# Final layer's scale, relu, residual add and output stores overlapped with the last aggregation

A Trainium2 kernel in raw Bass, reviewed for correctness before it was run.

## The reference

~~~python
import numpy as np
import jax
import jax.numpy as jnp
def _softmax(x, axis=-1):
    return jax.nn.softmax(x, axis=axis)
def _gelu(x):
    return jax.nn.gelu(x, approximate=True)
def _silu(x):
    return jax.nn.silu(x)
def _sigmoid(x):
    return jax.nn.sigmoid(x)
def _layernorm(x, axis=-1, eps=1e-05):
    m = jnp.mean(x, axis=axis, keepdims=True)
    v = jnp.var(x, axis=axis, keepdims=True)
    return (x - m) / jnp.sqrt(v + eps)
def _scatter_add(tgt, idx, src, axis=0):
    return tgt.at[idx].add(src)
def _segment_sum(src, seg, n):
    return jax.ops.segment_sum(src, seg, n)
kernel_name = 'mk_gnn_preln_d2_gnn_r8_27dfb2'
def setup_inputs(seed: int=0):
    np.random.seed(seed)
    _w = jnp.asarray
    def _rec_inputs():
        import jax
        import jax.numpy as jnp
        _gk = jax.random.key(seed)
        x = -0.0002117 + 1 * jax.random.normal(jax.random.fold_in(_gk, 1), (6250, 512), jnp.float32)
        src = jax.random.randint(jax.random.fold_in(_gk, 2), (100000,), 0, 6250, jnp.int32)
        dst = jnp.minimum((6250 * jax.random.uniform(jax.random.fold_in(_gk, 3), (100000,)) ** 2.0).astype(jnp.int32), 49999)
        _o = jnp.argsort(dst, stable=True)
        src = src[_o]
        dst = dst[_o]
        return (x, src, dst)
    x, src, dst = _rec_inputs()
    def _L0_gnn_setup():
        import jax, jax.numpy as jnp
        import numpy as np
        N = 6250
        E = 50000
        IN_FEATS = 512
        HEADS = 8
        OUT_FEATS = 64
        NEG_SLOPE = 0.2
        key = jax.random.key(seed)
        ks = jax.random.split(key, 12)
        HF = HEADS * OUT_FEATS
        s = 1.0 / np.sqrt(IN_FEATS)
        inp = {'feat': jax.random.normal(ks[0], (N, IN_FEATS), dtype=jnp.float32), 'src': jax.random.randint(ks[1], (E,), 0, N, dtype=jnp.int32), 'dst': jax.random.randint(ks[2], (E,), 0, N, dtype=jnp.int32), 'W_src': jax.random.normal(ks[3], (IN_FEATS, HF), dtype=jnp.float32) * s, 'b_src': jax.random.normal(ks[4], (HF,), dtype=jnp.float32) * 0.01, 'W_dst': jax.random.normal(ks[5], (IN_FEATS, HF), dtype=jnp.float32) * s, 'b_dst': jax.random.normal(ks[6], (HF,), dtype=jnp.float32) * 0.01, 'W_val': jax.random.normal(ks[7], (IN_FEATS, HF), dtype=jnp.float32) * s, 'b_val': jax.random.normal(ks[8], (HF,), dtype=jnp.float32) * 0.01, 'attn_l': jax.random.normal(ks[9], (HEADS, OUT_FEATS), dtype=jnp.float32) * 0.1, 'attn_r': jax.random.normal(ks[10], (HEADS, OUT_FEATS), dtype=jnp.float32) * 0.1}
        return inp
    _L0_gnn_all = _L0_gnn_setup()
    _L0_gnn_in = {k: v for k, v in _L0_gnn_all.items() if k in ('W_src', 'b_src', 'W_dst', 'b_dst', 'W_val', 'b_val', 'attn_l', 'attn_r')}
    del _L0_gnn_all
    def _L1_gnn_setup():
        import jax, jax.numpy as jnp
        import numpy as np
        N_NODES = 6250
        N_EDGES = 50000
        D = 512
        SELF_LOOP_W = 2.0
        def _gcn_layer(x, W, b, src, dst, n_nodes):
            h = x @ W
            ones = jnp.ones(src.shape[0], dtype=h.dtype)
            deg = jax.ops.segment_sum(ones, dst, num_segments=n_nodes) + SELF_LOOP_W
            dinv = jnp.where(deg > 0, jax.lax.rsqrt(deg), 0.0)
            norm = dinv[src] * dinv[dst]
            msgs = h[src] * norm[:, None]
            agg = jax.ops.segment_sum(msgs, dst, num_segments=n_nodes)
            agg = agg + h * (SELF_LOOP_W * dinv * dinv)[:, None]
            return agg + b
        key = jax.random.key(seed)
        k0, k1, k2, k3 = jax.random.split(key, 4)
        t_rep = jax.random.normal(k0, (N_NODES, D), dtype=jnp.float32)
        edge_index = jax.random.randint(k1, (2, N_EDGES), 0, N_NODES, dtype=jnp.int64)
        W1 = jax.random.normal(k2, (D, D), dtype=jnp.float32) / np.sqrt(D).astype(np.float32)
        b1 = jnp.zeros((D,), jnp.float32)
        W2 = jax.random.normal(k3, (D, D), dtype=jnp.float32) / np.sqrt(D).astype(np.float32)
        b2 = jnp.zeros((D,), jnp.float32)
        return {'t_rep': t_rep, 'edge_index': edge_index, 'W1': W1, 'b1': b1, 'W2': W2, 'b2': b2}
    _L1_gnn_all = _L1_gnn_setup()
    _L1_gnn_in = {k: v for k, v in _L1_gnn_all.items() if k in ('W1', 'b1', 'W2', 'b2')}
    del _L1_gnn_all
    return {'x': x, 'src': src, 'dst': dst, 'L0_gnn_W_src': _L0_gnn_in['W_src'], 'L0_gnn_b_src': _L0_gnn_in['b_src'], 'L0_gnn_W_dst': _L0_gnn_in['W_dst'], 'L0_gnn_b_dst': _L0_gnn_in['b_dst'], 'L0_gnn_W_val': _L0_gnn_in['W_val'], 'L0_gnn_b_val': _L0_gnn_in['b_val'], 'L0_gnn_attn_l': _L0_gnn_in['attn_l'], 'L0_gnn_attn_r': _L0_gnn_in['attn_r'], 'L1_gnn_W1': _L1_gnn_in['W1'], 'L1_gnn_b1': _L1_gnn_in['b1'], 'L1_gnn_W2': _L1_gnn_in['W2'], 'L1_gnn_b2': _L1_gnn_in['b2']}
def reference(x, src, dst, L0_gnn_W_src, L0_gnn_b_src, L0_gnn_W_dst, L0_gnn_b_dst, L0_gnn_W_val, L0_gnn_b_val, L0_gnn_attn_l, L0_gnn_attn_r, L1_gnn_W1, L1_gnn_b1, L1_gnn_W2, L1_gnn_b2):
    import jax
    import jax.numpy as jnp
    def _L0_gnn_ref(feat, src, dst, W_src, b_src, W_dst, b_dst, W_val, b_val, attn_l, attn_r):
        import jax, jax.numpy as jnp
        import numpy as np
        N = 6250
        E = 50000
        IN_FEATS = 512
        HEADS = 8
        OUT_FEATS = 64
        NEG_SLOPE = 0.2
        feat_src = (feat @ W_src + b_src).reshape(N, HEADS, OUT_FEATS)
        feat_dst = (feat @ W_dst + b_dst).reshape(N, HEADS, OUT_FEATS)
        feat_v = (feat @ W_val + b_val).reshape(N, HEADS, OUT_FEATS)
        el = jnp.einsum('nhf,hf->nh', feat_src, attn_l)
        er = jnp.einsum('nhf,hf->nh', feat_dst, attn_r)
        e = el[src] + er[dst]
        e = jnp.where(e >= 0, e, NEG_SLOPE * e)
        e_max = jax.ops.segment_max(e, dst, num_segments=N)
        e_max = jnp.where(jnp.isfinite(e_max), e_max, 0.0)
        exp_e = jnp.exp(e - e_max[dst])
        denom = jax.ops.segment_sum(exp_e, dst, num_segments=N)
        a = exp_e / jnp.maximum(denom[dst], 1e-16)
        msg = feat_v[src] * a[:, :, None]
        rst = jax.ops.segment_sum(msg, dst, num_segments=N)
        return rst.reshape(N, HEADS * OUT_FEATS)
    def _L1_gnn_ref(t_rep, edge_index, W1, b1, W2, b2):
        import jax, jax.numpy as jnp
        import numpy as np
        N_NODES = 6250
        N_EDGES = 50000
        D = 512
        SELF_LOOP_W = 2.0
        def _gcn_layer(x, W, b, src, dst, n_nodes):
            h = x @ W
            ones = jnp.ones(src.shape[0], dtype=h.dtype)
            deg = jax.ops.segment_sum(ones, dst, num_segments=n_nodes) + SELF_LOOP_W
            dinv = jnp.where(deg > 0, jax.lax.rsqrt(deg), 0.0)
            norm = dinv[src] * dinv[dst]
            msgs = h[src] * norm[:, None]
            agg = jax.ops.segment_sum(msgs, dst, num_segments=n_nodes)
            agg = agg + h * (SELF_LOOP_W * dinv * dinv)[:, None]
            return agg + b
        src, dst = (edge_index[0], edge_index[1])
        x = _gcn_layer(t_rep, W1, b1, src, dst, N_NODES)
        x = jax.nn.relu(x)
        x = _gcn_layer(x, W2, b2, src, dst, N_NODES)
        x = jax.nn.relu(x)
        return x
    edge_index = jnp.stack([src, dst])
    h = jnp.maximum(_layernorm(x, axis=-1), 0.0)
    x = x + _L0_gnn_ref(h, src, dst, L0_gnn_W_src, L0_gnn_b_src, L0_gnn_W_dst, L0_gnn_b_dst, L0_gnn_W_val, L0_gnn_b_val, L0_gnn_attn_l, L0_gnn_attn_r)
    h = jnp.maximum(_layernorm(x, axis=-1), 0.0)
    x = x + _L1_gnn_ref(h, edge_index, L1_gnn_W1, L1_gnn_b1, L1_gnn_W2, L1_gnn_b2)
    return x
_drawn_inputs = setup_inputs
def setup_inputs(seed=0):
    import zlib
    import numpy as np
    out = dict(_drawn_inputs(seed))
    spreads = {'L1_gnn_b1': (0.0, 0.1), 'L1_gnn_b2': (0.0, 0.1)}
    factors = {'L0_gnn_b_src': 8.0,
     'L0_gnn_W_dst': 2.978,
     'L0_gnn_b_dst': 8.0,
     'L0_gnn_b_val': 6.481,
     'L0_gnn_attn_r': 2.827}
    for name, (base, spread) in spreads.items():
        noise = np.random.default_rng([zlib.crc32(name.encode()), seed]).standard_normal(out[name].shape)
        drawn = base * np.exp(spread * noise) if base else spread * noise
        out[name] = jnp.asarray(drawn.astype(out[name].dtype))
    for name, factor in factors.items():
        out[name] = (out[name] * factor).astype(out[name].dtype)
    return out
~~~

## The kernel before

This version passed the check below.

Parts that the change does not touch are left out, as marked.

~~~python
import numpy as np
import concourse.bass as bass
from concourse import mybir
from contextlib import ExitStack
F32 = mybir.dt.float32
BF16 = mybir.dt.bfloat16
F16 = mybir.dt.float16
I32 = mybir.dt.int32
ALU = mybir.AluOpType
ACT = mybir.ActivationFunctionType
AX = mybir.AxisListType
ds = bass.ds
P = 128
N, E, D, H = 6250, 100000, 512, 8
F = D // H
KC = D // P
TILES = -(-N // P)
NP = TILES * P
LAST = N - (TILES - 1) * P
J = -(-E // P)
EP = J * P
SLOTS = 8
BANKS = 4
AW = D + H
# ... lines 25 to 32 left out
        self.blocks = -(-self.steps // P)
CUT = Cut(2)
CHUNK_BLOCKS = -(-J // P)
UNITS = J // 2
RING = (6, 8)
SIXTH = -(-2 ** 16 // 6)
GE = CUT.edges
GROUPS = CUT.groups
SP = CUT.steps
XL = 8
OS = 8
EARLY_X1 = 20
LATE_X1 = 16
ENDS = 16
LAG = 2
OFFS = 8
WORD = 1023
MSGS = 3
PAIRS = 3
WB = 12
ROW = 391
ROWS = EP // ROW
SEEK = 7
GROUPED = (0, 8, 24, TILES)
XACT = 3
AHEAD = 8
GCOLS = 194
PCOLS = J - GCOLS
PB = -(-PCOLS // P)
Q = 4
ZW = 184
KT = 4
NA = -(-TILES // KT)
PICKS_RUN = 12
V1 = 9
V_AT = (V1 + 18, V1 + 25)
EXP_AT = (V1 + 31, V1 + 32)
W_AT = (V1 + 36, V1 + 37, V1 + 37, V1 + 38, V1 + 39, V1 + 39, TILES, TILES)
HT = 4
ER_LOAD = 104
RDEN = 8
XR = 4
SHORT = 3
BIG = 1e38
EPS = 1e-5
SLOPE = 0.2
class Step:
    def __init__(self, k, j, count, inner, turn=None):
        self.k, self.j, self.count, self.inner, self.turn = k, j, count, inner, turn
    def live(self, lag=0):
        return self.inner or 0 <= self.k - lag < self.count
    def past(self, n, lag=0):
        return self.inner or self.k - lag >= n
def pipelined(eng, count, unroll, lag, body, tail=0):
    lo = -(-(lag + unroll) // unroll) * unroll
    hi = lo + (count - tail - lo) // unroll * unroll
    for k in range(lo):
        body(Step(k, k % unroll, count, False, k // unroll))
# ... lines 91 to 96 left out
def build(nc, x, src, dst, W_src, b_src, W_dst, b_dst, W_val, b_val, attn_l, attn_r, W1, b1, W2, b2, out):
    ctx = ExitStack()
    with ctx:
        def sb(name, shape, dt=F32):
            return ctx.enter_context(nc.sbuf_tensor(name, shape, dt))
        def ps(name, shape):
            return ctx.enter_context(nc.psum_tensor(name, shape, F32))
        def sem(name):
            return ctx.enter_context(nc.semaphore(name))
        def dram(name, shape, dt=F32):
            return nc.dram_tensor(name, shape, dt, kind="Internal").ap()
# ... lines 108 to 188 left out
        rows = rows_w[:, :, 0:D]
        setup = edge[:, J * H + J:J * H + J + (KC + 4) * D].rearrange("p (s n) -> p s n", n=D)
        W_dst_sb = setup[:, 0:KC, :]
        attn_sb = setup[:, KC:KC + 2, :]
        bsd_sb = setup[:, KC + 2:KC + 4, :]
        seek_ring = edge[:, J * H + J:J * H + J + 2 * SEEK * ROW].bitcast(I32).rearrange("p (s n) -> p s n", n=ROW)
        lasts_i = ends_row[:, 0:ROWS - 1]
        lasts = slot_i[0:1, 0:ROWS - 1].bitcast(F32)
        node, row_of, in_row = small[:, 4, :], small[:, 5, :], small[:, 7, :]
        elerT = rows_w[0:2 * H, 6:8, 0:D]
        b2_row = rows[:, 0, :]
        deg, eps_deg = small[:, 2, :], small[:, 3, :]
        def late_slot(k):
            return 2 * ((UNITS - RING[1] + k % LATE_X1 // 2) % RING[1]) + k % 2
        def x1_early(t):
            return early_x1[:, t, :] if t < 8 else rows[:, t - 8, :] if t < 16 else wmat[:, t - 16, 0:D]
        class Region:
            def __init__(self, ap):
                self.ap, self.at = ap, 0
            def __call__(self, n):
                self.at += n
                assert self.at <= self.ap.shape[1]
                return self.ap[:, self.at - n:self.at]
        part = Region(edge[:, :])
        fold = part(2 * KC * D).rearrange("p (s k n) -> p s k n", s=2, k=KC)
        bfold = part(2 * D).rearrange("p (s n) -> p s n", s=2)
        g_i = [src_group[0:1, 0:GROUPS], src_group[0:1, GROUPS:2 * GROUPS]]
# ... lines 216 to 255 left out
        def ht_out(slot):
            return rows[:, (4, 5, 0, 1)[slot], :]
        def acc(t):
            return big[:, ds(t * AW, D)]
        def first(t):
# ... lines 261 to 348 left out
        def _(dve):
# ... lines 350 to 377 left out
            def moments(n, at):
# ... lines 379 to 382 left out
                dve.wait_ge(ln_set, begun + 3)
                dve.tensor_tensor(ln[:, 3, at], ln[:, 1, at], ln[:, 1, at], ALU.mult).then_inc(ln_set, 1)
                dve.tensor_scalar(ln[:, 0, at], ln[:, 0, at], 0.5, None, ALU.mult).then_inc(ln_set, 1)
                dve.tensor_scalar(ln[:, 2, at], ln[:, 2, at], 1.0 / D, None, ALU.mult).then_inc(ln_set, 1)
                dve.wait_ge(ln_set, begun + 6)
                dve.scalar_tensor_tensor(ln[:, 1, at], ln[:, 3, at], 0.25, ln[:, 2, at], ALU.mult, ALU.add).then_inc(ln_set, 1)
                dve.wait_ge(std_set, n + 1)
                dve.reciprocal(ln[:, 2, at], ln[:, 3, at]).then_inc(ln_set, 1)
                dve.wait_ge(ln_set, begun + 8)
                dve.scalar_tensor_tensor(ln[:, 1, at], ln[:, 0, at], -1.0, ln[:, 2, at], ALU.mult, ALU.mult).then_inc(ln_set, 1)
            statistics(range(1))
            dve.wait_ge(stat_set, GROUPED[1])
# ... lines 395 to 546 left out
            def pick(s):
# ... lines 548 to 559 left out
                if s.live(2):
# ... lines 561 to 563 left out
                    dve.tensor_tensor(picked[:, par, :, :, :],
                                      sum_ps[(s.j - 2) % 4][:, 0:Q * NA * H].rearrange("p (q h a) -> p q h a", q=Q, h=H),
                                      a_hot[:, par, :, :].unsqueeze(2).to_broadcast([P, Q, H, NA]),
                                      ALU.mult).then_inc(el_masked, 1)
                if s.live(3):
                    g, par = s.k - 3, (s.j - 3) % 2
# ... lines 570 to 687 left out
            def aggregate_weighted(a):
                offs, need, slot = [None], [None], [None]
                def step(s):
                    if s.j % OFFS == 0:
                        if s.live():
# ... lines 693 to 700 left out
                    if s.live():
                        weights = w_ps[s.j // WB][:, s.j % WB, :].rearrange("p (c h) -> p c h", c=2)
                        if s.j % WB == 0:
                            dve.wait_ge(w_ps_set, s.turn * 2 + (s.j // WB + 1))
                        if s.j % 2 == 0:
                            dve.wait_ge(a["rows_ready"], need[0][s.j % OFFS // 2] & WORD)
                        got = rows_wmat[:, ds(slot[0][s.j % OFFS], 2 * AW)].rearrange("p (c n) -> p c n", c=2)
                        dve.tensor_tensor(msgs[:, s.j % MSGS, :, 0:D].rearrange("p c (h f) -> p c h f", f=F),
                                          got[:, :, 0:D].rearrange("p c (h f) -> p c h f", f=F),
                                          weights.unsqueeze(3).to_broadcast([P, 2, H, F]), ALU.mult).then_inc(msg_set, 1)
                    if s.live(LAG):
                        w, bank = s.k - LAG, (s.j - LAG) % PAIRS
                        dve.wait_ge(a["step_sum"], w + 1)
                        if s.past(1, LAG):
                            dve.wait_ge(a["acc_added"], 2 * w)
                        o = offs[0][s.j % OFFS]
                        for half, bank_ps in enumerate((sum_ps[bank], half_ps[bank])):
                            part = big[:, ds(o + half * (AW // 2), AW // 2)]
                            dve.tensor_tensor(part, part, bank_ps[:, 0:AW // 2], ALU.add).then_inc(a["acc_added"], 1)
                pipelined(dve, SP, 2 * WB, LAG, step)
            def aggregate(a):
                offs = [None]
                def step(s):
                    if s.j % OFFS == 0:
                        offs[0] = load_offs(s.k)
                    if s.live(LAG):
                        w, bank = s.k - LAG, (s.j - LAG) % BANKS
                        dve.wait_ge(a["step_sum"], w + 1)
                        if s.past(1, LAG):
                            dve.wait_ge(a["acc_added"], w)
                        o = offs[0][s.j % OFFS]
                        dve.tensor_tensor(big[:, ds(o, D)], big[:, ds(o, D)], sum_ps[bank][:, :], ALU.add).then_inc(a["acc_added"], 1)
                pipelined(dve, SP, OFFS, LAG, step)
            dve.wait_ge(tabs_in, 64)
            dve.wait_ge(big_zeroed, 1)
            aggregate_weighted(agg[0])
            def bank_out(m, s, lag):
                if s.live(lag):
                    t, par = s.k - lag, (s.j - lag) % 2
                    dve.wait_ge(m["turned"], t + 1)
                    if s.past(2, lag):
                        dve.wait_ge(m["summed"], t - 1)
                    dve.tensor_copy(rows[:, 4 + par, :], tr[par][:, :]).then_inc(m["hT_set"], 1)
            dve.wait_ge(bval_in, 16)
            dve.wait_ge(agg[0]["acc_added"], 2 * SP)
            den = big[:, :].rearrange("p (t n) -> p t n", n=AW)[:, :, D:AW]
            def invert(lo, hi, before):
                dve.tensor_scalar(rden[:, lo:hi, :], den[:, lo:hi, :], 1e-16, None, ALU.max).then_inc(rden_set, 1)
                dve.wait_ge(rden_set, before + 1)
                dve.reciprocal(rden[:, lo:hi, :], rden[:, lo:hi, :]).then_inc(rden_set, 1)
                dve.wait_ge(rden_set, before + 2)
            invert(0, RDEN, 0)
            def begin_tile(s):
                t = s.k
                a_t = acc(t).rearrange("p (h f) -> p h f", f=F)
                dve.tensor_tensor(a_t, a_t, rden[:, t, :].unsqueeze(2).to_broadcast([P, H, F]),
                                  ALU.mult).then_inc(xr_scaled, 1)
                dve.wait_ge(xr_in[s.j], (t - s.j) * (16 // XR) + (16 + xr_before[s.j]))
                dve.scalar_tensor_tensor(xr_ring[:, s.j, :], bias[:, :], ind[:, ds(t, 1)], xr_ring[:, s.j, :],
                                         ALU.mult, ALU.add).then_inc(xb_set, 1)
            def tile_moments(t, par):
                wait_alone("dve", dve, x1_set, t + 1)
                dve.bn_stats(x1_stats[:, par, :], acc(t)).then_inc(x1_stat, 1)
                wait_alone("dve", dve, x1_stat, t + 1)
                dve.bn_aggr(mv[:, par, :], x1_stats[:, par, :]).then_inc(x1_var, 1)
            def tile_scale(t, par, reused):
# ... lines 767 to 771 left out
                dve.tensor_scalar(nmr[:, par:par + 1], mv[:, par, 0:1], rstd[:, par:par + 1], -1.0,
                                  ALU.mult, ALU.mult).then_inc(x1_nmr, 1)
            def residual(s):
                first_tiles = not s.inner and s.k < SHORT + 3
                if not s.inner and s.k == RDEN - 2:
                    invert(RDEN, TILES, 2)
                if s.live():
                    begin_tile(s)
                if s.live(1):
                    tile_moments(s.k - 1, (s.j - 1) % 2)
                if first_tiles and 1 <= s.k <= SHORT:
                    tile_scale(s.k - 1, (s.k - 1) % 2, s.k >= 3)
                if s.live(2) and not (first_tiles and s.k - 2 < SHORT):
                    tile_scale(s.k - 2, s.j % 2, s.past(2, 2))
                if first_tiles and 2 <= s.k < SHORT + 2:
                    bank_out(mids[0], s, 2)
                if not (first_tiles and s.k - 3 < SHORT):
                    bank_out(mids[0], s, 3)
            pipelined(dve, TILES, XR, 3, residual)
            dve.wait_ge(mids[0]["seeded"], TILES)
            aggregate(agg[1])
            dve.wait_ge(b_in[0], 16)
            dve.wait_ge(agg[1]["acc_added"], SP)
            def between(s):
                if s.live():
                    t = s.k
                    dve.scalar_tensor_tensor(acc(t), acc(t), dinv[:, ds(t, 1)], bias[:, :],
                                             ALU.mult, ALU.add).then_inc(mids[1]["y_set"], 1)
                bank_out(mids[1], s, 2)
                if s.live(4):
                    t = s.k - 4
                    dve.wait_ge(mids[1]["seeded"], t + 1)
                    dve.scalar_tensor_tensor(acc(t), b2_row, small[:, 6, ds(t, 1)], acc(t),
                                             ALU.mult, ALU.add).then_inc(b_added, 1)
            dve.wait_ge(b_in[1], 16)
            pipelined(dve, TILES, 2, 4, between)
            dve.wait_ge(b_added, TILES)
            aggregate(agg[2])
            def finish(t, x1):
                dve.wait_ge(relu_set, t + 1)
                dve.tensor_tensor(acc(t), acc(t), x1, ALU.add).then_inc(out_set, 1)
            dve.wait_ge(x1_early_in, 16 * EARLY_X1)
            for t in range(EARLY_X1):
                finish(t, x1_early(t))
            dve.wait_ge(x1_in[0], 16 * LATE_X1 + x1_before[0])
            for k in range(TILES - EARLY_X1):
                if k >= LATE_X1 and k % 2 == 0:
                    n = 1 + (k - LATE_X1) // 2
                    dve.wait_ge(x1_in[n], 16 * min(2, TILES - EARLY_X1 - k) + x1_before[n])
                finish(k + EARLY_X1, gcn_ring[:, late_slot(k), :])
        def load_x(eng, c):
            eng.dma_start(big[:, c * XL * D:(c + 1) * XL * D].rearrange("p (t d) -> p t d", d=D),
                          x[c * XL * P:(c + 1) * XL * P, :].rearrange("(t p) d -> p t d", p=P)).then_inc(x_in[c], 16)
        @block.sync
        def _(sp):
            with nc.allow_non_contiguous_dma(reason="last dst of every row of the search"):
                sp.dma_start(lasts_i, dst[0:(ROWS - 1) * ROW].rearrange("(r e) -> r e", e=ROW)[:, ROW - 1:ROW].rearrange(
                    "r e -> e r")).then_inc(lasts_in, 16)
            sp.dma_start(W_src_sb[:, :, :], W_src.rearrange("(k p) n -> p k n", p=P)).then_inc(fold_in, 16)
            sp.dma_start(attn_sb[:, 0, :], on_all(attn_l.rearrange("h f -> (h f)"))).then_inc(fold_in, 16)
            sp.dma_start(bsd_sb[:, 0, :], on_all(b_src)).then_inc(fold_in, 16)
            sp.dma_start(W_dst_sb, W_dst.rearrange("(k p) n -> p k n", p=P)).then_inc(fold_in, 16)
# ... lines 834 to 891 left out
                sp.dma_start(by_block[0:rows_in, lo:lo + n, :], low_T[0:rows_in, lo:lo + n, :]).then_inc(low_kept, 16)
            sp.wait_ge(low_kept, 16 * len(low_blocks()))
            def load_tabs():
                sp.wait_ge(ends_kept, 16)
                sp.wait_ge(tabs_kept, 48)
                sp.dma_start(ends_row[:, 0:UNITS], ends_tab).then_inc(tabs_in, 16)
                for n in range(2):
                    sp.dma_start(slot_row[n], slot_tab[n].rearrange("b p -> (b p)")[0:SP].rearrange(
                        "(a n) -> a n", a=1)).then_inc(tabs_in, 16)
                with nc.allow_non_contiguous_dma(reason="the count of every second step"):
                    sp.dma_start(need_row, need_tab.rearrange("b p -> (b p)")[0:SP].rearrange(
                        "(a n two) -> a n two", a=1, two=2)[:, :, 1]).then_inc(tabs_in, 16)
            def load_x1(k):
                done = x1_in[0] if k < LATE_X1 else x1_in[1 + (k - LATE_X1) // 2]
                t = k + EARLY_X1
                sp.dma_start(gcn_ring[:, late_slot(k), :], x1_tab[t * P:(t + 1) * P, :]).then_inc(done, 16)
            def count_rows(a):
                for g in range(UNITS):
                    u = g % a["units"]
                    sp.wait_ge(a["rows_in"][u], a["rows_before"][u] + g // a["units"] * 32 + 32)
                    sp.sem_inc(a["rows_ready"], 1)
            def refill(done, units):
                _, ends = nc.values_load_multi_w_load_instructions(
                    ends_row[:, UNITS - units:UNITS - 1], engines=(mybir.EngineType.SP,), min_val=1,
                    max_val=SP, skip_runtime_bounds_check_because="clamped when the table is made")
                for n in range(units):
                    sp.wait_ge(done, ends[n] & WORD if n < units - 1 else SP)
                    for c in range(2):
                        load_x1(2 * n + c)
            def load_low(s):
                if s.past(4):
                    sp.wait_ge(src_hot_set, (s.k - 3) * (KT - 1))
                    sp.wait_ge(far_dist, s.k - 3)
                if not s.inner and s.k == ER_LOAD:
                    all_landed(sp, er_scattered, TILES)
                    sp.dma_start(er.rearrange("p j h -> p (j h)"),
                                 er_tab[0:EP, :].rearrange("(p j) h -> p (j h)", j=J)).then_inc(er_in, 16)
                sp.dma_start(low_all[:, s.j, :], low_tab[ds(s.k * Q, Q), :].rearrange("q n -> (q n)").rearrange(
                    "(a n) -> a n", a=1).broadcast_to([P, Q * P])).then_inc(low_in[s.j], 16)
            pipelined(sp, PCOLS // Q, 4, 0, load_low, tail=PCOLS // Q - ER_LOAD)
            with nc.allow_non_contiguous_dma(reason="one step of the tables per partition"):
                sp.dma_start(need_tab.rearrange("b p -> p b"), need_i[:, :]).then_inc(tabs_kept, 16)
                for n in range(2):
# ... lines 935 to 944 left out
            sp.wait_ge(msg_set, SP)
            sp.wait_ge(agg[0]["onehot_set"], SP)
            def load_xr(t, slot):
                sp.dma_start(xr_ring[:, slot, :], x[ds(t * P, P), :]).then_inc(xr_in[slot], 16)
            for t in range(2):
                load_xr(t, t)
# ... lines 951 to 953 left out
            def keep_table(m, tab, s, lag):
                if s.live(lag):
                    t, par = s.k - lag, (s.j - lag) % 2
                    sp.wait_ge(m["tab_set"], t + 1)
                    sp.dma_start(tab[ds(t * P, P), :], rows[:, 6 + par, :]).then_inc(m["kept"][par], 16)
            def residual(s):
                if s.live(2):
                    t = s.k - 2
                    sp.wait_ge(x1_set, t + 1)
                    sp.dma_start(x1_tab[ds(t * P, P), :], acc(t)).then_inc(x1_kept[s.j % 2], 16)
                    ahead = t + XR
                    if s.inner or ahead < TILES - 1:
                        load_xr(ahead, (s.j + 2) % XR)
                    elif ahead == TILES - 1:
                        sp.dma_start(xr_ring[0:LAST, ahead % XR, :], x[ahead * P:N, :]).then_inc(xr_in[ahead % XR], 16)
                keep_table(mids[0], h2_tab, s, 5)
            pipelined(sp, TILES, XR, 5, residual, tail=3)
            sp.wait_ge(xb_set, TILES)
            sp.dma_start(bias[:, :], on_all(b1)).then_inc(b_in[0], 16)
            sp.wait_ge(x1_set, TILES)
            sp.dma_start(b2_row, on_all(b2)).then_inc(b_in[1], 16)
            sp.wait_ge(mids[0]["summed"], TILES)
            sp.dma_start(wmat[:, :, 0:D], W2.rearrange("(k p) n -> p k n", p=P)).then_inc(mids[1]["w_in"], 16)
            all_kept(sp, x1_kept)
            count_rows(agg[1])
            sp.wait_ge(agg[1]["step_sum"], SP)
            for t in range(8):
                sp.dma_start(x1_early(t), x1_tab[t * P:(t + 1) * P, :]).then_inc(x1_early_in, 16)
            def between(s):
                keep_table(mids[1], h3_tab, s, 0)
            pipelined(sp, TILES, 2, 0, between)
            all_kept(sp, mids[1]["kept"])
            sp.wait_ge(b_added, TILES)
            for t in range(8, EARLY_X1):
                sp.dma_start(x1_early(t), x1_tab[t * P:(t + 1) * P, :]).then_inc(x1_early_in, 16)
            count_rows(agg[2])
            refill(agg[2]["step_sum"], agg[2]["units"])
            for t in range(TILES):
                sp.wait_ge(out_set, t + 1)
                n = min(P, N - t * P)
                sp.dma_start(out[t * P:t * P + n, :], acc(t)[0:n, :]).then_inc(out_kept, 16)
                if EARLY_X1 <= t < TILES - LATE_X1:
                    load_x1(t - EARLY_X1 + LATE_X1)
            sp.wait_ge(out_kept, 16 * TILES)
        @block.gpsimd
        def _(pool):
            pool.memset(pad_i[:, 0, :], 0).then_inc(pad_set, 1)
            pool.memset(pad_i[:, 1, :], NP - 1).then_inc(pad_set, 1)
            pool.memset(first(TILES - 1), 0.0).then_inc(pad_set, 1)
            pool.memset(edgecols_i[:, :], -1).then_inc(pad_set, 1)
            pool.memset(zeros, 0.0).then_inc(pad_set, 1)
            pool.memset(ident[:, :], 0.0).then_inc(const_set, 1)
            pool.memset(ones[:, :], 1.0).then_inc(const_set, 1)
            pool.memset(shift[:, :], 0.0).then_inc(const_set, 1)
            pool.memset(epsc[:, :], EPS).then_inc(const_set, 1)
# ... lines 1009 to 1021 left out
            for s, w in enumerate((W_src_sb, W_dst_sb)):
                pool.tensor_tensor(bfold[:, s, :], bsd_sb[:, s, :], attn_sb[:, s, :], ALU.mult).then_inc(dve_setup, 1)
                pool.tensor_tensor(fold[:, s, :, :], w[:, :, :], attn_sb[:, s, :].unsqueeze(1).to_broadcast([P, KC, D]),
                                   ALU.mult).then_inc(dve_setup, 1)
            pool.wait_ge(edges_kept, 64)
            by_row = dst_rows.rearrange("g e -> (g e)").rearrange("(r e) -> r e", e=ROW)
# ... lines 1028 to 1067 left out
            for b in range(CUT.blocks):
                if b >= 2:
                    pool.wait_ge(w_turned, 4 * (b - 1))
                pool.indirect_dma_start(w_rows[:, b % 2, :], None, w_tab,
                                        bass.IndirectOffsetOnAxis(ap=gidx[:, b:b + 1], axis=0)).then_inc(w_in[b], 16)
            def gather(tab, a, ring, done):
                units, ends = a["units"], None
                for g in range(UNITS):
                    u, past = g % units, g - units
                    if past >= 0:
                        if past % ENDS == 0:
                            _, ends = nc.values_load_multi_w_load_instructions(
                                ends_row[:, past:min(past + ENDS, UNITS - units)], engines=(mybir.EngineType.Pool,),
                                min_val=1, max_val=SP, skip_runtime_bounds_check_because="clamped when the table is made")
                        wait_alone("pool", pool, done, ends[past % ENDS] & WORD)
                    for c in range(2):
                        n = 2 * g + c
# ... lines 1085 to 1091 left out
            def residual(s):
                if s.live():
                    t = s.k
                    wait_alone("pool", pool, xr_scaled, t + 1)
                    wait_alone("pool", pool, xb_set, t + 1)
                    pool.tensor_tensor(acc(t), acc(t), xr_ring[:, s.j, :], ALU.add).then_inc(x1_set, 1)
            pipelined(pool, TILES, XR, 0, residual)
            pool.wait_ge(x1_set, TILES)
# ... lines 1100 to 1104 left out
        def _(act):
# ... lines 1106 to 1109 left out
            def load_ht(t, slot):
                act.dma_start(ht_ring[:, slot, :], ht_tab[ds(t, 1), :, :].rearrange("a p n -> p (a n)")).then_inc(ht_in[slot], 16)
            def deviations(n, at):
                act.wait_ge(ln_set, 9 * n + 7)
# ... lines 1114 to 1116 left out
            for k in range(TILES + 6):
# ... lines 1118 to 1120 left out
                if k < TILES:
# ... lines 1122 to 1124 left out
                    act.activation(rows[:, 2 + t % 2, :], first(t), ACT.Relu,
                                   bias=ln[:, 1, t:t + 1], scale=ln[:, 2, t:t + 1]).then_inc(h_set, 1)
                if 1 <= k <= TILES:
                    t = k - 1
# ... lines 1129 to 1145 left out
            def value(s):
# ... lines 1147 to 1153 left out
                act.wait_ge(v_set, t + 1)
                act.dma_start(v_tab[ds(t * P, P), :], rows[:, par, :]).then_inc(v_kept[par], 16)
            pipelined(act, V1, HT, 0, value)
            act.wait_ge(dve_prep, marks["hist"])
            act.activation(small[:, 6, :], hist[:, :], ACT.Sqrt, bias=twoc[:, 0:1]).then_inc(std_set, 1)
            def far(s):
# ... lines 1160 to 1165 left out
                act.activation(src_hot[:, par, KT - 1, :], src_far[:, par, :], ACT.Relu,
                               bias=ones[:, 0:1], scale=-1.0).then_inc(far_set, 1)
            pipelined(act, PCOLS // Q, 4, 0, far)
            def exponentials(half):
# ... lines 1170 to 1182 left out
                for n in range(2):
                    if t == EXP_AT[n]:
                        exponentials(n)
                for n, at in enumerate(W_AT):
                    if t == at:
                        place_odd(n)
                if t < TILES:
                    value(Step(t, t % HT, TILES, False))
            def weights_out(n, b):
                at = ds(n * WB, WB) if isinstance(n, int) and n * WB + WB <= SP or not isinstance(n, int) else slice(n * WB, SP)
                n_w = WB if not isinstance(n, int) else min(WB, SP - n * WB)
                act.activation(w_ps[b][:, 0:n_w, :], w_step[:, at, :], ACT.Copy).then_inc(w_ps_set, 1)
            def make_onehots(a):
                def step(s):
                    n = s.k
                    if s.past(1):
                        act.wait_ge(a["onehot_set"], n)
                    for c in range(2):
                        act.activation(dist[:, c, :], iota[:, :], ACT.Abs,
                                       bias=ndrel[:, ds(n * 2 + c, 1)]).then_inc(a["dist_set"], 1)
                    act.wait_ge(a["dist_set"], 2 * n + 2)
                    if s.past(2):
                        act.wait_ge(a["step_sum"], n - 1)
                    if a["weighted"]:
                        act.activation(msgs[:, s.j % MSGS, :, D:AW], w_step[:, ds(n, 1), :].rearrange("p w (c h) -> p (w c) h", c=2),
                                       ACT.Copy)
                    act.activation(onehot[:, s.j % 2, :, :], dist[:, :, :], ACT.Relu,
                                   bias=ones[:, 0:1], scale=-1.0).then_inc(a["onehot_set"], 1)
                    if a["weighted"] and s.j % WB == 2:
                        half = s.j // WB
                        batch = s.turn * 2 + (half + 1)
                        if s.inner or batch * WB < SP:
                            weights_out(batch, (half + 1) % 2)
                if a["weighted"]:
                    pipelined(act, SP, 2 * WB, 0, step, tail=2 * WB)
                else:
                    pipelined(act, SP, 4, 0, step)
            all_placed(act)
            weights_out(0, 0)
            make_onehots(agg[0])
            def table_out(m, s, lag):
                if s.live(lag):
                    t, par = s.k - lag, (s.j - lag) % 2
                    act.wait_ge(m["summed"], t + 1)
                    if s.past(2, lag):
                        act.wait_ge(m["kept"][par], slot_total(t - 2, par))
                    act.activation(rows[:, 6 + par, :], mm[par][:, :], ACT.Copy).then_inc(m["tab_set"], 1)
                    if m is mids[0]:
                        act.wait_ge(x1_kept[par], slot_total(t, par))
                    act.activation(acc(t), mm[par][:, :], ACT.Copy, scale=2.0).then_inc(m["seeded"], 1)
            def normalized(t, par, reused):
                act.wait_ge(x1_nmr, t + 1)
                if reused:
                    act.wait_ge(mids[0]["turned"], t - 1)
                act.activation(rows[:, 2 + par, :], acc(t), ACT.Relu,
                               bias=nmr[:, par:par + 1], scale=rstd[:, par:par + 1]).then_inc(mids[0]["h_set"], 1)
            def residual(s):
                first_tiles = not s.inner and s.k < SHORT + 2
                if s.live(1):
                    t, par = s.k - 1, (s.j - 1) % 2
                    act.wait_ge(x1_var, t + 1)
                    act.activation(std[:, par:par + 1], mv[:, par, 1:2], ACT.Sqrt,
                                   bias=eps_deg[:, ds(t, 1)], scale=deg[:, ds(t, 1)]).then_inc(x1_std, 1)
                if first_tiles and 1 <= s.k <= SHORT:
                    normalized(s.k - 1, (s.k - 1) % 2, s.k >= 3)
                if s.live(2) and not (first_tiles and s.k - 2 < SHORT):
                    normalized(s.k - 2, s.j % 2, s.past(2, 2))
                table_out(mids[0], s, 4)
            pipelined(act, TILES, 2, 4, residual)
            make_onehots(agg[1])
            def between(s):
                if s.live(1):
                    t, par = s.k - 1, (s.j - 1) % 2
                    act.wait_ge(mids[1]["y_set"], t + 1)
                    if s.past(2, 1):
                        act.wait_ge(mids[1]["turned"], t - 1)
                    act.activation(rows[:, 2 + par, :], acc(t), ACT.Relu,
                                   scale=dinv[:, ds(t, 1)]).then_inc(mids[1]["h_set"], 1)
                table_out(mids[1], s, 3)
            pipelined(act, TILES, 2, 3, between)
            make_onehots(agg[2])
            act.wait_ge(agg[2]["acc_added"], SP)
            def finish(s):
                act.activation(acc(s.k), acc(s.k), ACT.Relu, scale=dinv[:, ds(s.k, 1)]).then_inc(relu_set, 1)
            pipelined(act, TILES, 7, 0, finish)
        @block.tensor
        def _(pe):
            pe.wait_ge(ident_set, 2)
            pe.wait_ge(dve_prep, marks["lasts"])
            pe.matmul(hist_ps[:, 0:ROWS - 1], ones[0:1, :], lasts, start=True, stop=True).then_inc(pe_prep, 1)
            def turn(bank, slot, done):
                for k in range(KC):
                    last = nc.tensor.transpose(bank[:, k * P:(k + 1) * P], rows[:, slot, k * P:(k + 1) * P], ident[:, :])
                last.then_inc(done, 1)
            def product(bank, slot, rhs, done):
                for k in range(KC):
                    last = nc.tensor.matmul(bank, rows[:, slot, k * P:(k + 1) * P], rhs(k), start=(k == 0), stop=(k == KC - 1))
                last.then_inc(done, 1)
            for k in range(TILES + 8):
                if k < TILES:
# ... lines 1283 to 1393 left out
            for n in range(2):
                values(V_AT[n] - values_done[0])
                pe.wait_ge(dve_prep, marks["ends"][n])
                for i in range(2):
                    last = pe.transpose(misc[0:H, i * P:(i + 1) * P], tail_st[:, i, :], ident[:, :])
# ... lines 1399 to 1405 left out
            def aggregate_weighted(a):
                def step(s):
                    w, bank = s.k, s.j % PAIRS
                    pe.wait_ge(a["onehot_set"], w + 1)
                    pe.wait_ge(msg_set, w + 1)
                    if s.past(PAIRS):
                        pe.wait_ge(a["acc_added"], 2 * (w - PAIRS + 1))
                    for n in range(2):
                        for bank_ps, lo, hi in ((sum_ps[bank], 0, AW // 2), (half_ps[bank], AW // 2, AW)):
                            last = pe.matmul(bank_ps[:, 0:hi - lo], onehot[:, s.j % 2, n, :], msgs[:, s.j % MSGS, n, lo:hi],
                                             start=(n == 0), stop=(n == 1))
                    last.then_inc(a["step_sum"], 1)
                pipelined(pe, SP, 4 * PAIRS, 0, step)
            def aggregate(a):
                need, slot = [None], [None]
                def step(s):
                    w, bank = s.k, s.j % BANKS
                    if s.j == 0:
# ... lines 1424 to 1429 left out
                    if s.j % 2 == 0:
                        pe.wait_ge(a["rows_ready"], need[0][s.j // 2] & WORD)
                    pe.wait_ge(a["onehot_set"], w + 1)
                    if s.past(BANKS):
                        pe.wait_ge(a["acc_added"], w - BANKS + 1)
                    for n in range(2):
                        last = pe.matmul(sum_ps[bank][:, :], onehot[:, s.j % 2, n, :], edge[:, ds(slot[0][s.j] + n * D, D)],
                                         start=(n == 0), stop=(n == 1))
                    last.then_inc(a["step_sum"], 1)
                pipelined(pe, SP, OFFS, 0, step)
            all_placed(pe)
            pe.wait_ge(v_set, TILES)
            aggregate_weighted(agg[0])
            def dense_layer(m, lag):
                pe.wait_ge(m["w_in"], 16)
                def step(s):
                    if s.live(lag):
                        t, par = s.k - lag, (s.j - lag) % 2
# ... lines 1448 to 1463 left out
_INS = ["x", "src", "dst", "L0_gnn_W_src", "L0_gnn_b_src", "L0_gnn_W_dst", "L0_gnn_b_dst", "L0_gnn_W_val", "L0_gnn_b_val",
        "L0_gnn_attn_l", "L0_gnn_attn_r", "L1_gnn_W1", "L1_gnn_b1", "L1_gnn_W2", "L1_gnn_b2"]
def kernel(**inputs):
# ... lines 1467 to 1470 left out
    for name in _INS:
        a = np.ascontiguousarray(inputs[name])
        arrays[name] = a
        args.append(nc.dram_tensor(name, a.shape, mybir.dt.from_np(a.dtype), kind="ExternalInput").ap())
    out = nc.dram_tensor("out", [N, D], F32, kind="ExternalOutput").ap()
# ... lines 1476 to 1478 left out
~~~

## The change

The last GCN aggregation visits edges sorted by destination, so a node tile receives no more sums after a step that depends only on its index, whatever the graph. The change uses that bound (`SETTLED = UNITS`) to finish tiles while the aggregation still runs. The vector engine applies the `dinv` scale and the relu and adds the saved residual. The scalar engine stores each finished tile and refills a ring of 20 residual buffers, replacing the separate finishing pass and the reload into the gather ring.

~~~diff
--- before.py
+++ after.py
@@ -41,9 +41,9 @@
 SP = CUT.steps
 XL = 8
 OS = 8
 EARLY_X1 = 20
-LATE_X1 = 16
+OUT_LAG = 8
 ENDS = 16
 LAG = 2
 OFFS = 8
 WORD = 1023
@@ -72,8 +72,9 @@
 ER_LOAD = 104
 RDEN = 8
 XR = 4
 SHORT = 3
+SETTLED = UNITS
 BIG = 1e38
 EPS = 1e-5
 SLOPE = 0.2
 class Step:
@@ -197,11 +198,10 @@
         node, row_of, in_row = small[:, 4, :], small[:, 5, :], small[:, 7, :]
         elerT = rows_w[0:2 * H, 6:8, 0:D]
         b2_row = rows[:, 0, :]
         deg, eps_deg = small[:, 2, :], small[:, 3, :]
-        def late_slot(k):
-            return 2 * ((UNITS - RING[1] + k % LATE_X1 // 2) % RING[1]) + k % 2
-        def x1_early(t):
+        def x1_buffer(t):
+            t = t % EARLY_X1
             return early_x1[:, t, :] if t < 8 else rows[:, t - 8, :] if t < 16 else wmat[:, t - 16, 0:D]
         class Region:
             def __init__(self, ap):
                 self.ap, self.at = ap, 0
@@ -717,9 +717,9 @@
                         for half, bank_ps in enumerate((sum_ps[bank], half_ps[bank])):
                             part = big[:, ds(o + half * (AW // 2), AW // 2)]
                             dve.tensor_tensor(part, part, bank_ps[:, 0:AW // 2], ALU.add).then_inc(a["acc_added"], 1)
                 pipelined(dve, SP, 2 * WB, LAG, step)
-            def aggregate(a):
+            def aggregate(a, settled):
                 offs = [None]
                 def step(s):
                     if s.j % OFFS == 0:
                         offs[0] = load_offs(s.k)
@@ -729,9 +729,11 @@
                         if s.past(1, LAG):
                             dve.wait_ge(a["acc_added"], w)
                         o = offs[0][s.j % OFFS]
                         dve.tensor_tensor(big[:, ds(o, D)], big[:, ds(o, D)], sum_ps[bank][:, :], ALU.add).then_inc(a["acc_added"], 1)
-                pipelined(dve, SP, OFFS, LAG, step)
+                    if settled and not s.inner and s.k < SP:
+                        settled(s.k)
+                pipelined(dve, SP, OFFS, LAG, step, tail=(SP - SETTLED) * bool(settled))
             dve.wait_ge(tabs_in, 64)
             dve.wait_ge(big_zeroed, 1)
             aggregate_weighted(agg[0])
             def bank_out(m, s, lag):
@@ -788,9 +790,9 @@
                 if not (first_tiles and s.k - 3 < SHORT):
                     bank_out(mids[0], s, 3)
             pipelined(dve, TILES, XR, 3, residual)
             dve.wait_ge(mids[0]["seeded"], TILES)
-            aggregate(agg[1])
+            aggregate(agg[1], None)
             dve.wait_ge(b_in[0], 16)
             dve.wait_ge(agg[1]["acc_added"], SP)
             def between(s):
                 if s.live():
@@ -805,21 +807,28 @@
                                              ALU.mult, ALU.add).then_inc(b_added, 1)
             dve.wait_ge(b_in[1], 16)
             pipelined(dve, TILES, 2, 4, between)
             dve.wait_ge(b_added, TILES)
-            aggregate(agg[2])
-            def finish(t, x1):
+            def rectify(t):
+                dve.tensor_scalar(acc(t), acc(t), dinv[:, t:t + 1], 0.0, ALU.mult, ALU.max).then_inc(relu_set, 1)
+            def add_x1(t):
+                if t == 0:
+                    dve.wait_ge(x1_early_in, 16 * EARLY_X1)
+                if t >= EARLY_X1:
+                    n, turn = (t - EARLY_X1) % OS, (t - EARLY_X1) // OS
+                    dve.wait_ge(x1_in[n], 16 * turn + (16 + x1_before[n]))
                 dve.wait_ge(relu_set, t + 1)
-                dve.tensor_tensor(acc(t), acc(t), x1, ALU.add).then_inc(out_set, 1)
-            dve.wait_ge(x1_early_in, 16 * EARLY_X1)
-            for t in range(EARLY_X1):
-                finish(t, x1_early(t))
-            dve.wait_ge(x1_in[0], 16 * LATE_X1 + x1_before[0])
-            for k in range(TILES - EARLY_X1):
-                if k >= LATE_X1 and k % 2 == 0:
-                    n = 1 + (k - LATE_X1) // 2
-                    dve.wait_ge(x1_in[n], 16 * min(2, TILES - EARLY_X1 - k) + x1_before[n])
-                finish(k + EARLY_X1, gcn_ring[:, late_slot(k), :])
+                dve.tensor_tensor(acc(t), acc(t), x1_buffer(t), ALU.add).then_inc(out_set, 1)
+            def settled(k):
+                t = k - LAG - SETTLED
+                if 0 <= t - 1 < TILES:
+                    add_x1(t - 1)
+                if 0 <= t < TILES:
+                    rectify(t)
+            aggregate(agg[2], settled)
+            dve.wait_ge(agg[2]["acc_added"], SP)
+            for k in range(SP + LAG, SETTLED + LAG + TILES + 1):
+                settled(k)
         def load_x(eng, c):
             eng.dma_start(big[:, c * XL * D:(c + 1) * XL * D].rearrange("p (t d) -> p t d", d=D),
                           x[c * XL * P:(c + 1) * XL * P, :].rearrange("(t p) d -> p t d", p=P)).then_inc(x_in[c], 16)
         @block.sync
@@ -900,25 +909,13 @@
                         "(a n) -> a n", a=1)).then_inc(tabs_in, 16)
                 with nc.allow_non_contiguous_dma(reason="the count of every second step"):
                     sp.dma_start(need_row, need_tab.rearrange("b p -> (b p)")[0:SP].rearrange(
                         "(a n two) -> a n two", a=1, two=2)[:, :, 1]).then_inc(tabs_in, 16)
-            def load_x1(k):
-                done = x1_in[0] if k < LATE_X1 else x1_in[1 + (k - LATE_X1) // 2]
-                t = k + EARLY_X1
-                sp.dma_start(gcn_ring[:, late_slot(k), :], x1_tab[t * P:(t + 1) * P, :]).then_inc(done, 16)
             def count_rows(a):
                 for g in range(UNITS):
                     u = g % a["units"]
                     sp.wait_ge(a["rows_in"][u], a["rows_before"][u] + g // a["units"] * 32 + 32)
                     sp.sem_inc(a["rows_ready"], 1)
-            def refill(done, units):
-                _, ends = nc.values_load_multi_w_load_instructions(
-                    ends_row[:, UNITS - units:UNITS - 1], engines=(mybir.EngineType.SP,), min_val=1,
-                    max_val=SP, skip_runtime_bounds_check_because="clamped when the table is made")
-                for n in range(units):
-                    sp.wait_ge(done, ends[n] & WORD if n < units - 1 else SP)
-                    for c in range(2):
-                        load_x1(2 * n + c)
             def load_low(s):
                 if s.past(4):
                     sp.wait_ge(src_hot_set, (s.k - 3) * (KT - 1))
                     sp.wait_ge(far_dist, s.k - 3)
@@ -977,24 +974,17 @@
             all_kept(sp, x1_kept)
             count_rows(agg[1])
             sp.wait_ge(agg[1]["step_sum"], SP)
             for t in range(8):
-                sp.dma_start(x1_early(t), x1_tab[t * P:(t + 1) * P, :]).then_inc(x1_early_in, 16)
+                sp.dma_start(x1_buffer(t), x1_tab[t * P:(t + 1) * P, :]).then_inc(x1_early_in, 16)
             def between(s):
                 keep_table(mids[1], h3_tab, s, 0)
             pipelined(sp, TILES, 2, 0, between)
             all_kept(sp, mids[1]["kept"])
             sp.wait_ge(b_added, TILES)
             for t in range(8, EARLY_X1):
-                sp.dma_start(x1_early(t), x1_tab[t * P:(t + 1) * P, :]).then_inc(x1_early_in, 16)
+                sp.dma_start(x1_buffer(t), x1_tab[t * P:(t + 1) * P, :]).then_inc(x1_early_in, 16)
             count_rows(agg[2])
-            refill(agg[2]["step_sum"], agg[2]["units"])
-            for t in range(TILES):
-                sp.wait_ge(out_set, t + 1)
-                n = min(P, N - t * P)
-                sp.dma_start(out[t * P:t * P + n, :], acc(t)[0:n, :]).then_inc(out_kept, 16)
-                if EARLY_X1 <= t < TILES - LATE_X1:
-                    load_x1(t - EARLY_X1 + LATE_X1)
             sp.wait_ge(out_kept, 16 * TILES)
         @block.gpsimd
         def _(pool):
             pool.memset(pad_i[:, 0, :], 0).then_inc(pad_set, 1)
@@ -1191,9 +1181,9 @@
             def weights_out(n, b):
                 at = ds(n * WB, WB) if isinstance(n, int) and n * WB + WB <= SP or not isinstance(n, int) else slice(n * WB, SP)
                 n_w = WB if not isinstance(n, int) else min(WB, SP - n * WB)
                 act.activation(w_ps[b][:, 0:n_w, :], w_step[:, at, :], ACT.Copy).then_inc(w_ps_set, 1)
-            def make_onehots(a):
+            def make_onehots(a, settled=None):
                 def step(s):
                     n = s.k
                     if s.past(1):
                         act.wait_ge(a["onehot_set"], n)
@@ -1212,12 +1202,14 @@
                         half = s.j // WB
                         batch = s.turn * 2 + (half + 1)
                         if s.inner or batch * WB < SP:
                             weights_out(batch, (half + 1) % 2)
+                    if settled and not s.inner:
+                        settled(n)
                 if a["weighted"]:
                     pipelined(act, SP, 2 * WB, 0, step, tail=2 * WB)
                 else:
-                    pipelined(act, SP, 4, 0, step)
+                    pipelined(act, SP, 4, 0, step, tail=(SP - SETTLED) * bool(settled))
             all_placed(act)
             weights_out(0, 0)
             make_onehots(agg[0])
             def table_out(m, s, lag):
@@ -1259,13 +1251,25 @@
                     act.activation(rows[:, 2 + par, :], acc(t), ACT.Relu,
                                    scale=dinv[:, ds(t, 1)]).then_inc(mids[1]["h_set"], 1)
                 table_out(mids[1], s, 3)
             pipelined(act, TILES, 2, 3, between)
-            make_onehots(agg[2])
-            act.wait_ge(agg[2]["acc_added"], SP)
-            def finish(s):
-                act.activation(acc(s.k), acc(s.k), ACT.Relu, scale=dinv[:, ds(s.k, 1)]).then_inc(relu_set, 1)
-            pipelined(act, TILES, 7, 0, finish)
+            def out_and_x1(t):
+                act.wait_ge(out_set, t + 1)
+                n = min(P, N - t * P)
+                act.dma_start(out[t * P:t * P + n, :], acc(t)[0:n, :]).then_inc(out_kept, 16)
+                ahead = t + EARLY_X1
+                if ahead < TILES:
+                    n, turn = t % OS, t // OS
+                    if turn:
+                        act.wait_ge(x1_in[n], 16 * turn + x1_before[n])
+                    act.dma_start(x1_buffer(ahead), x1_tab[ahead * P:(ahead + 1) * P, :]).then_inc(x1_in[n], 16)
+            def settled(k):
+                t = k - SETTLED - OUT_LAG
+                if 0 <= t < TILES:
+                    out_and_x1(t)
+            make_onehots(agg[2], settled)
+            for k in range(SP, SETTLED + OUT_LAG + TILES):
+                settled(k)
         @block.tensor
         def _(pe):
             pe.wait_ge(ident_set, 2)
             pe.wait_ge(dve_prep, marks["lasts"])
~~~

## The check

The check is the build for the chip, then a run in the instruction-level simulator with its race detector on. The run must end, and the outputs must be finite and agree with the reference within bounds. The ways it can end:

A. it passes
B. a data race: two accesses to the same memory (SBUF, PSUM or DRAM) that nothing orders, a PSUM bank conflict among them
C. a semaphore race: a wait that different increments can meet, or an increment or clear that is not ordered with a wait and can change what the wait sees
D. deadlock or hang: instructions wait on each other for ever, whether the build finds the cycle, the simulator stops, or the run times out
E. NaN or inf turns up in an output or on the way
F. wrong values: finite, but they differ from the reference by more than the check allows
G. a read of memory that was never written or still holds another tile's data, or an access out of bounds
H. the build refuses the kernel: no space, an operand or instruction that the hardware rules do not allow, or a check of the builder such as low-precision accumulation
I. the chip stops the program with an error

## The review, before the run

**Sizes.** `TILES` = 49, `J` = 782, `UNITS` = `SETTLED` = 391. `CUT.steps` is not shown. The `need_tab` view `"(a n two) -> a n two"` over `[0:SP]` needs an even `SP`. 391 units cut by 49 tiles give 439 or 440 steps, so `SP` = 440. The new tail `range(SP, SETTLED + OUT_LAG + TILES)` = 440..447 also implies `SP` below 448.

**Settling bound: safe.** The segment of unit g in tile t is step g + t, or earlier, so tile t ends no later than step 391 + t. `settled(k)` on the vector engine takes t = k − 393, after the add of step w = k − 2 = 391 + t. The add's own `dve.wait_ge(a["acc_added"], w)` covers all earlier steps but not step w itself. By the square-root distribution of `dst`, step 391 is near tile 39 and step 437 is in tile 48. No `rectify(t)` with t ≤ 46 therefore meets the unwaited add. Only the last tiles need the full `acc_added` wait. The Trainium skill's page "VectorE: DVE Perf Modes" says program order does not make a same-engine read-after-write safe.

**Unrolled tails: safe.** The vector loop has lo = 16 and hi = 16 + (391 − 16)//8·8 = 384. The scalar loop has hi = 388. The first useful calls are at k = 393 and k = 399, both past the dynamic loops, so every `t` is a Python integer.

**Which k reach `settled` on the vector engine: least trust.** `pipelined` with lag 2 must run k = 0..441, because the adds of steps 438 and 439 happen at k = 440 and 441. The call is guarded by `if settled and not s.inner and s.k < SP`, so the last call inside the loop is k = 439, where t = 46. That gives `rectify(46)` and `add_x1(45)`.

After the loop comes `for k in range(SP + LAG, SETTLED + LAG + TILES + 1)`, which is `range(442, 443)`. Its only call has t = 49, which does `add_x1(48)` and no rectify. Nobody calls k = 440 or k = 441. So `rectify(47)`, `rectify(48)`, `add_x1(46)` and `add_x1(47)` are never emitted.

**Counts.**
- `relu_set` is now raised only by `rectify`, for t = 0..46, and ends at 47. `add_x1(48)` does `dve.wait_ge(relu_set, 49)`, so the vector engine waits for ever on its own semaphore.
- `out_set` stops at 46. The scalar engine's `out_and_x1(46)` waits for 47.
- `out_kept` reaches 16·46, while sync waits for `16 * TILES`.

The guard fits a tail starting at `SP`; the tail starting at `SP + LAG` fits an unguarded call. Together they leave a gap of `LAG` trips. It would be harmless only if `SP` were at least 443.

**Residual ring: safe.** Tile t + 20 reuses the buffer of tile t after `act.wait_ge(out_set, t + 1)`. Eight `x1_in` semaphores serve 29 reloads, and each turn waits for the previous one before issuing. The vector wait `16 * turn + (16 + x1_before[n])` matches. The last reload, tile 48, is issued at t = 28, well before the stall.

**DRAM order: safe.** The scalar engine has waited on `x1_kept` for every tile in `table_out`, so its reads of `x1_tab` are ordered.

**Cross-engine cycle inside the overlap: none.** At step 399 + t the scalar engine waits for an add that the vector engine issues at k = 394 + t. That add needs one-hots only up to step 392 + t.

**Shapes and numerics: safe.** The last store uses 106 rows. Scale-then-max equals the earlier relu with scale. No PSUM access is added.

Chances: A 7%, B 4%, C 2%, D 82%, E 1%, F 1%, G 1%, H 2%, I 0%.

Forecast: D

## The result

The version deadlocked.

~~~text
DeadlockException: Deadlock detected!
simulate(): machine quiescent with 6 timeline(s) still parked — deadlock:
  core 0 I-26156: parked on SemWait { wait: SyncWait { sync_type: semaphore, id: 243, ant_name: Some("out_set"), wait_mode: sem_ge_imm, wait_value: Some(47), wait_reg: None }, receive_overhead_ns: 4 }
  core 0 I-28986: parked on DeviceAcquire { device: Engine { engine: DVE, component: WAIT_STAGE }, role: OTHER, parts: DeviceParts { mask: 65535, mode: 0 } }
  core 0 I-28987: parked on SemWait { wait: SyncWait { sync_type: semaphore, id: 246, ant_name: Some("out_kept"), wait_mode: sem_ge_imm, wait_value: Some(784), wait_reg: None }, receive_overhead_ns: 0 }
  core 0 I-28994: parked on SemWait { wait: SyncWait { sync_type: semaphore, id: 97, ant_name: Some("barrier_Pool_Activation_PE_DVE_SP_release"), wait_mode: sem_ge_imm, wait_value: Some(1), wait_reg: None }, receive_overhead_ns: 12 }
  core 0 I-29000: parked on SemWait { wait: SyncWait { sync_type: semaphore, id: 96, ant_name: Some("barrier_Pool_Activation_PE_DVE_SP_gather"), wait_mode: sem_ge_imm, wait_value: Some(4), wait_reg: None }, receive_overhead_ns: 8 }
  core 0 I-5191: parked on SemWait { wait: SyncWait { sync_type: semaphore, id: 242, ant_name: Some("relu_set"), wait_mode: sem_ge_imm, wait_value: Some(49), wait_reg: None }, receive_overhead_ns: 7 }
  The program has branches, so an instruction said to be still to come may never run.
  Core 0: DVE is stuck at I-5191 (TensorTensor, kernel.py:820): relu_set (Sem242) is 47 and must be >= 49. Everything found on this core that adds to it has run; DVE I-5156 (TensorScalarPtr, kernel.py:812) is the last in program order.
  Core 0: PL is stuck at I-29000 (EventSemaphore, just after kernel.py:1075): barrier_Pool_Activation_PE_DVE_SP_gather (Sem96) is 1 and must be >= 4. DVE I-28995 (Drain, just after kernel.py:820) would add 1, but comes 2 instructions after I-5191, where DVE is stuck; 2 more instructions would add to it.
  Core 0: ACT is stuck at I-26156 (DMACopy, kernel.py:1258): out_set (Sem243) is 46 and must be >= 47. DVE I-5191 (TensorTensor, kernel.py:820) would add 1, but DVE is stuck at it.
  Core 0: SP is stuck at I-28987 (UnconditionalBranch): out_kept (Sem246) is 736 and must be >= 784. ACT I-26156 (DMACopy, kernel.py:1258) would add 16, but ACT is stuck at it; 2 more instructions would add to it.
  Core 0: PE is stuck at I-28994 (EventSemaphore): barrier_Pool_Activation_PE_DVE_SP_release (Sem97) is 0 and must be >= 1. PL I-29001 (EventSemaphore) would add 4, but comes 1 instruction after I-29000, where PL is stuck.
~~~

## The repair

A later version passed the same check. Against the failing version:

~~~diff
--- before.py
+++ after.py
@@ -820,19 +820,19 @@
                 dve.tensor_tensor(acc(t), acc(t), x1_buffer(t), ALU.add).then_inc(out_set, 1)
             def settled(k):
                 t = k - LAG - SETTLED
                 if 0 <= t - 1 < TILES:
                     add_x1(t - 1)
                 if 0 <= t < TILES:
                     rectify(t)
             aggregate(agg[2], settled)
             dve.wait_ge(agg[2]["acc_added"], SP)
-            for k in range(SP + LAG, SETTLED + LAG + TILES + 1):
+            for k in range(SP, SETTLED + LAG + TILES + 1):
                 settled(k)
         def load_x(eng, c):
             eng.dma_start(big[:, c * XL * D:(c + 1) * XL * D].rearrange("p (t d) -> p t d", d=D),
                           x[c * XL * P:(c + 1) * XL * P, :].rearrange("(t p) d -> p t d", p=P)).then_inc(x_in[c], 16)
         @block.sync
         def _(sp):
             with nc.allow_non_contiguous_dma(reason="last dst of every row of the search"):
                 sp.dma_start(lasts_i, dst[0:(ROWS - 1) * ROW].rearrange("(r e) -> r e", e=ROW)[:, ROW - 1:ROW].rearrange(
                     "r e -> e r")).then_inc(lasts_in, 16)
~~~

## Why

Two lines on the vector engine disagree about which trips belong to whom. The in-loop call is guarded by `if settled and not s.inner and s.k < SP:`. The loop that finishes the work afterwards is `for k in range(SP + LAG, SETTLED + LAG + TILES + 1):`. The guard stops at k = SP − 1, and the outer loop starts at SP + LAG, so `LAG` = 2 values of k are called by neither.

`SETTLED` = `UNITS` = 391 and `TILES` = 49. `CUT.steps` is left out, but the message fixes it. `settled(k)` uses t = k − 393 and calls `add_x1(t - 1)`, then `rectify(t)`. `relu_set` is raised only by `rectify` and ended at 47, so `rectify(0)` to `rectify(46)` ran. The last of these is at k = 439, which gives SP = 440. The outer loop is then `range(442, 443)`, whose single call has t = 49 and so issues only `add_x1(48)`. Nothing emits k = 440 (`add_x1(46)`, `rectify(47)`) or k = 441 (`add_x1(47)`, `rectify(48)`).

The loop body did run at k = 440 and 441. The adds of steps 438 and 439 happen there, and the vector engine passed `dve.wait_ge(agg[2]["acc_added"], SP)`, which stands before the outer loop. Only the calls to `settled` were suppressed.

The stall follows in code order:
- After that wait comes `add_x1(48)` with `dve.wait_ge(relu_set, t + 1)`, that is 49 against 47. The two raises that should precede it do not exist. The report says that everything found that adds to `relu_set` has run. This is a missing increment, not a cycle.
- `out_set` has 46 raises, from `add_x1(0)` to `add_x1(45)`. The next one in the vector program is `add_x1(48)` itself, which is stuck. The scalar engine has issued stores 0 to 45 and waits in `out_and_x1(46)` for 47.
- `out_kept` holds 46 × 16 = 736. The sync engine stands at `sp.wait_ge(out_kept, 16 * TILES)`, which is 784.
- Pool and the tensor engine are at the closing barrier, which needs the stuck engines.

The missing adds matter as well as the missing scales. With `rectify(47)` and `rectify(48)` alone, `out_set` would reach 47, and the store of tile 47 would still wait for 48. That variant was not run.

The repair changes one line, starting the outer loop at `SP`. It now runs k = 440, 441 and 442. That emits `add_x1(46)`, `rectify(47)`, `add_x1(47)`, `rectify(48)` and `add_x1(48)` in that order. Both semaphores reach 49 and `out_kept` reaches 784. This is a cure: the four missing operations are real work on the last tiles, no wait was weakened, and the later version passed the whole check.

The guard stays and is consistent with the new start. Dropping the guard instead would also close the gap. However, `rectify(48)` would then run at k = 441, after the add of step 439 with just `add_x1(47)` between them. The only `acc_added` wait there is `dve.wait_ge(a["acc_added"], w)`, which does not cover step 439. After the loop, the full wait comes first. That alternative was not run, so what the check would say of it is not settled.

The scalar engine's own tail, `range(SP, SETTLED + OUT_LAG + TILES)`, has no lag and was already complete. It is unchanged, as are the residual ring and its `x1_in` waits.

## On a chip

It would hang on a chip as well, because the four vector instructions are absent from the program and no timing can raise `relu_set` from 47 to 49. The Trainium skill's page "Debugging Trainium Hangs" names unsatisfiable semaphore waits as a cause of kernel hangs; no chip run is shown.

## The review in hindsight

The review named the fault and chose the right letter. The deciding step was to list the values of k that actually call `settled`: up to 439 under the guard, then `range(442, 443)`. From that it read off what was missing: "So `rectify(47)`, `rectify(48)`, `add_x1(46)` and `add_x1(47)` are never emitted."

Its counts match the report exactly: `relu_set` 47 against 49, `out_set` 46 against 47, and `out_kept` at 16·46 = 736.

Its value of `SP` was inferred, since `Cut` is left out, but the review bounded the risk by stating that the gap is harmless only for `SP` of at least 443. The run agrees with 440. No real flaw shows in the steps that led to the forecast.

## What to carry to other kernels

When per-trip work is moved into a software-pipelined loop and finished by a second loop, write down the last index the first loop's guard admits and the first index of the second, with numbers. They must be neighbours. A loop that runs to count + lag but guards its extra work with `k < count` hands over at count, not at count + lag. Then compare the total increments of each semaphore with the largest value waited for: 47 raises against a wait for 49 shows the hang before any run.
